# A change to a kernel

A Trainium2 kernel in Tile for eight cores. Each change is traced through the code before it is run; then its result is given, and at the end why.

## The inputs

From the reference program:

~~~python
kernel_name = 'mk_conv_attn_hybrid_d2_conv_nchw128_1196d4'
~~~

The reference program's inputs, by name, type and shape, before any split over the cores:

~~~text
x: bfloat16 [4, 128, 64, 64]
L0_conv_w_reduce: bfloat16 [32, 128]
L0_conv_b_reduce: bfloat16 [32]
L0_conv_w_span: bfloat16 [392, 32]
L0_conv_b_span: bfloat16 [392]
L1_attn_w_qkv: bfloat16 [384, 128]
L1_attn_w_proj: bfloat16 [128, 128]
L1_attn_b_proj: bfloat16 [128]
L1_ffn_sigma: bfloat16 [16]
L1_ffn_phi: bfloat16 [4096, 16]
L1_ffn_M_u: bfloat16 [4, 3, 128, 128]
L1_ffn_M_phi_plus: bfloat16 [4, 16, 128, 128]
L1_ffn_M_phi_minus: bfloat16 [4, 16, 128, 128]
L1_ffn_log_weights: bfloat16 [4]
L1_ffn_gumbel: bfloat16 [4]
~~~

## The kernel

This version passes the check below.

~~~python
import contextlib
import numpy as np
import ml_dtypes
import concourse.bass as bass
import concourse.tile as tile
from concourse import mybir
from concourse.libnrt import PhysicalAddress, logical_to_physical_core_id
from concourse.replica_groups import get_dma_mask_from_physical
from concourse.kernels.custom_comms.mesh import tile_mesh_alltoall_device
BF = mybir.dt.bfloat16
F32 = mybir.dt.float32
I32 = mybir.dt.int32
ALU = mybir.AluOpType
ACTF = mybir.ActivationFunctionType
AX = mybir.AxisListType
GROUPS = [list(range(8))]
def input_shard_spec():
    return {"x": (("core_a", "core_b"), None, None, None)}
def _bf(a):
    return np.ascontiguousarray(a).astype(ml_dtypes.bfloat16)
def _constants():
    p = np.arange(32)
    f1 = np.arange(32)
    f2 = np.arange(128)
    l = np.arange(128)
    al = 2 * np.pi * (f1[None, :] + 0.5) * p[:, None] / 64.0
    ca, sa = np.cos(al), np.sin(al)
    c = {}
    d1 = np.stack([ca, -sa], axis=1)
    c["d1"] = _bf(d1.reshape(32, 2, 8, 4).transpose(2, 0, 1, 3))
    db = np.zeros((4, 32, 4, 32, 2))
    for j in range(4):
        db[j, :, j, :, 0] = ca
        db[j, :, j, :, 1] = -sa
    c["db"] = _bf(db.transpose(0, 1, 3, 4, 2).reshape(128, 256))
    fr = f1[:, None] + 64.0 * f2[None, :] + 0.5
    th = 2 * np.pi * np.mod(fr[:, :, None] * l[None, None, :], 8192.0) / 8192.0
    C, S = np.cos(th), np.sin(th)
    F = np.zeros((8, 2, 64, 2, 4, 128, 3))
    Cx = C.reshape(8, 4, 128, 2, 64).transpose(0, 4, 3, 1, 2)
    Sx = S.reshape(8, 4, 128, 2, 64).transpose(0, 4, 3, 1, 2)
    F[:, 0, ..., 1] = Cx
    F[:, 0, ..., 2] = -Sx
    F[:, 0, ..., 0] = Sx
    F[:, 1, ..., 1] = Sx
    F[:, 1, ..., 2] = Cx
    F[:, 1, ..., 0] = -Cx
    c["F2"] = _bf(F.reshape(8, 128, 2 * 4 * 384))
    G = np.zeros((8, 128, 4, 2, 2, 64, 2))
    Cg = C.reshape(8, 4, 128, 2, 64).transpose(0, 2, 1, 3, 4)
    Sg = S.reshape(8, 4, 128, 2, 64).transpose(0, 2, 1, 3, 4)
    G[:, :, :, 0, :, :, 0] = Cg
    G[:, :, :, 0, :, :, 1] = Sg
    G[:, :, :, 1, :, :, 0] = -Sg
    G[:, :, :, 1, :, :, 1] = Cg
    c["G2"] = _bf(G.transpose(0, 1, 2, 3, 4, 6, 5).reshape(8, 128, 4 * 2 * 2 * 128))
    I1 = np.zeros((2, 8, 4, 2, 2, 32))
    caf = ca.T.reshape(8, 4, 32)
    saf = sa.T.reshape(8, 4, 32)
    for w in range(2):
        I1[w, :, :, 0, w, :] = caf / 4096.0
        I1[w, :, :, 1, w, :] = -saf / 4096.0
    I1 = I1.reshape(1, 128, 2, 32)
    mk = np.zeros((4, 1, 1, 32))
    for i in range(4):
        mk[i, ..., : 32 >> i] = 1.0
    c["I1"] = _bf((I1 * mk).reshape(4, 128, 64))
    sb = np.zeros((128, 128 * 3 + 256))
    sb[:, 0:128] = np.eye(128)
    sb[:, 128:256] = np.eye(128) - 1.0 / 128
    sb[:, 256:384] = 1.0 / 128
    q = np.arange(64)
    m = np.where(q[None, :] > q[:, None], -1.0e4 * 32**0.5, 0.0)
    sb[:, 384:448] = np.concatenate([m, m], 0)
    par = np.arange(128) % 64 % 2
    sb[:, 448] = 1.0 - 2.0 * par
    sb[:, 449] = (np.arange(128) // 16) % 2 == 0
    sb[:, 450] = (np.arange(128) // 16) % 2 == 1
    for t in range(3):
        sb[t, 452 + t] = 1.0
    sb[32, 460] = 1.0
    sb[96, 460] = 1.0
    sb[:, 464:468] = np.array([8.0, 9.0, 10.0, 11.0])[None, :]
    sb[:, 512:640] = 1.0
    c["sb"] = _bf(sb)
    ch = np.arange(128)
    c["z"] = np.zeros(16384, ml_dtypes.bfloat16)
    c["ga"] = (ch[:, None] // 4 == ch[None, :] // 4).astype(np.float32) / 4.0
    return c
def kernel(tc, ins, outs):
    nc = tc.nc
    cst = {k: nc.inline_tensor(v, "cst_" + k) for k, v in _constants().items()}
    pid = nc.partition_id()
    ph = pid % 2
    x_in, out = ins["x"], outs[0]
    load = {"a": 0.0, "d": 0.0}
    def evac(o, i, n, bf=False, eng=None):
        ca = 0.06 + n * 0.00083
        cd = 0.07 + n * (0.00052 if bf else 0.00104)
        if eng is None:
            eng = "a" if load["a"] + ca <= load["d"] + cd else "d"
        if eng == "a":
            load["a"] += ca
            return nc.scalar.copy(o, i)
        load["d"] += cd
        return nc.vector.tensor_copy(o, i)
    with contextlib.ExitStack() as es:
        P = es.enter_context(tc.tile_pool(name="persist", bufs=1))
        ps = es.enter_context(tc.tile_pool(name="psum", bufs=1, space=bass.MemoryType.PSUM))
        def one(name, tag="one", bufs=4):
            return ps.tile([128, 512], F32, tag=tag, bufs=bufs, name=name)
        def oneb(name, tag="one"):
            return ps.tile([128, 1024], BF, tag=tag, bufs=4, name=name)
        nc.scalar.preload_act_table_set("natural_log_exp_and_others")
        sbc = P.tile([128, 640], BF, name="sbc")
        ident = sbc[:, 0:128]
        cmat = sbc[:, 128:256]
        onesm = sbc[:, 256:384]
        cmask = sbc[:, 384:448]
        colf = P.tile([128, 20], F32, name="colf")
        sign = colf[:, 0:1]
        m0 = colf[:, 1:2]
        m1 = colf[:, 2:3]
        ga = P.tile([128, 128], F32, name="ga")
        lgt = P.tile([1, 2, 4], BF, name="lgt")
        XA = P.tile([128, 64, 32], BF, name="XA")
        PH = P.tile([128, 4, 256], BF, name="PH")
        PHh = P.tile([128, 4, 256], BF, name="PHh")
        F2 = P.tile([128, 2, 4, 384], BF, name="F2")
        G2 = P.tile([128, 4, 2, 2, 128], BF, name="G2")
        I1 = P.tile([128, 64], BF, name="I1")
        DB = P.tile([128, 256], BF, name="DB")
        A = P.tile([128, 128, 128], BF, name="A")
        wq = P.tile([128, 3, 128], BF, name="wq")
        wp = P.tile([128, 128], BF, name="wp")
        bcol = P.tile([128, 1], BF, name="bcol")
        bcf = P.tile([128, 1], F32, name="bcf")
        WT = P.tile([128, 4, 128], BF, name="WT")
        eps = P.tile([128, 1], F32, name="eps")
        nc.gpsimd.memset(eps[:], 1e-5)
        def rsqrt(o, i):
            nc.scalar.activation(o, i, ACTF.Ln, bias=eps[:, 0:1])
            nc.scalar.activation(o, o, ACTF.Exp, scale=-0.5)
        W1 = es.enter_context(tc.tile_pool(name="w1", bufs=1))
        Wt = {}
        def gen_tiles(q, pool):
            Wt[q] = pool.tile([128, 128, 128], BF, tag="W", name="W")
        def gen(q, i, narrow):
            f, hf = q // 2, q % 2
            if narrow:
                us = ((i, 0), (i + 1, 64))
                pws = [one("pwg", "w", 4) for _ in us]
                for j in range(4):
                    for (u, g), pw_ in zip(us, pws):
                        nc.tensor.matmul(
                            pw_[:, 128 * j : 128 * j + 128],
                            lhsT=A[g : g + 64, :, 4 * u + j],
                            rhs=PH[g : g + 64, f, 128 * hf : 128 * hf + 128],
                            start=True,
                            stop=True,
                            tile_position=(g, 0),
                        )
            else:
                us = ((i, 0),)
                pws = [one("pwg", "w", 4)]
                for j in range(4):
                    nc.tensor.matmul(
                        pws[0][:, 128 * j : 128 * j + 128],
                        lhsT=A[:, :, 4 * i + j],
                        rhs=PHh[:, f, 128 * hf : 128 * hf + 128],
                        start=True,
                        stop=True,
                    )
            for (u, g), pw_ in zip(us, pws):
                evac(Wt[q][:, :, 4 * u : 4 * u + 4], pw_[:].rearrange("p (e c) -> p c e", c=128), 512)
        fills = []
        def fill(n):
            for _ in range(n):
                if fills:
                    q, i = fills.pop(0)
                    fills.pop(0)
                    gen(q, i, True)
        with tc.tile_pool(name="stage0", bufs=1) as S0:
            xsb = S0.tile([128, 4096], BF, name="xsb")
            xd = x_in[:, :, :, :].rearrange("o c h w -> (o c) (h w)")
            for k in range(4):
                nc.sync.dma_start(xsb[:, 1024 * k : 1024 * k + 1024], xd[:, 1024 * k : 1024 * k + 1024])
            wsr = S0.tile([98, 4, 128], BF, name="wsr")
            nc.vector.memset(wsr[:], 0.0)
            wrr = S0.tile([128, 128], BF, name="wrr")
            nc.vector.memset(wrr[:], 0.0)
            nc.scalar.dma_start(sbc[:], cst["sb"][:, :])
            ws_in = ins["L0_conv_w_span"][:, :].rearrange("(t p) r -> p t r", p=98)
            bs_in = ins["L0_conv_b_span"][:].rearrange("(t p) -> p t", p=98)
            for o in (0, 64):
                nc.scalar.dma_start(wsr[:, :, o : o + 32], ws_in)
                nc.scalar.dma_start(wsr[:, :, o + 32 : o + 33], bs_in.unsqueeze(2))
            nc.scalar.dma_start(wrr[0:32, :], ins["L0_conv_w_reduce"][:, :])
            nc.scalar.dma_start(wrr[64:96, :], ins["L0_conv_w_reduce"][:, :])
            nc.gpsimd.dma_start(ga[:], cst["ga"][:, :])
            nc.gpsimd.dma_start(lgt[:, 0, :], ins["L1_ffn_log_weights"][:].unsqueeze(0))
            nc.gpsimd.dma_start(lgt[:, 1, :], ins["L1_ffn_gumbel"][:].unsqueeze(0))
            rb = S0.tile([128, 1], BF, name="rb")
            nc.gpsimd.memset(rb[:], 0.0)
            nc.sync.dma_start(rb[0:32, :], ins["L0_conv_b_reduce"][:].unsqueeze(1))
            nc.sync.dma_start(rb[64:96, :], ins["L0_conv_b_reduce"][:].unsqueeze(1))
            phi = S0.tile([32, 128, 16], BF, name="phi")
            nc.sync.dma_start(phi[:], ins["L1_ffn_phi"][:, :].rearrange("(p l) k -> p l k", p=32))
            d1 = S0.tile([32, 2, 4], BF, name="d1")
            nc.sync.dma_start(d1[:].rearrange("p a b -> p (a b)"), cst["d1"][bass.ds(pid, 1), :, :, :].rearrange("o p a b -> (o p) (a b)"))
            sg = S0.tile([128, 16], BF, name="sg")
            nc.sync.dma_start(sg[:], ins["L1_ffn_sigma"][:].partition_broadcast(128))
            nc.sync.dma_start(wq[:], ins["L1_attn_w_qkv"][:, :].rearrange("(t p) c -> p t c", p=128))
            nc.sync.dma_start(wp[:], ins["L1_attn_w_proj"][:, :])
            nc.sync.dma_start(bcol[:], ins["L1_attn_b_proj"][:].unsqueeze(1))
            nc.sync.dma_start(F2[:].rearrange("p a b c -> p (a b c)"), cst["F2"][bass.ds(pid, 1), :, :].rearrange("o p f -> (o p) f"))
            for g in (32, 96):
                nc.sync.dma_start(A[g : g + 32].rearrange("p a b -> p (a b)"), cst["z"][:].partition_broadcast(32))
            MG = S0.tile([128, 8, 16, 10, 10], BF, name="MG")
            flat = lambda ap: ap.rearrange("p g x a b -> p (g x a b)").bitcast(F32)
            nc.vector.memset(flat(MG[:, 0:2]), 0.0)
            nc.gpsimd.memset(flat(MG[:, 2:8]), 0.0)
            XP = S0.tile([128, 2, 38, 38], BF, name="XP")
            nc.gpsimd.memset(XP[:].rearrange("p t a b -> p (t a b)").bitcast(F32), 0.0)
            nc.vector.tensor_copy(colf[:], sbc[:, 448:468])
            pw1 = oneb("pw1")
            for t in range(4):
                nc.tensor.transpose(pw1[:, 98 * t : 98 * t + 98], wsr[:, t, :], ident[0:98, 0:98])
            wst = S0.tile([128, 8, 7, 7], BF, name="wst")
            nc.scalar.copy(wst[:].rearrange("p g a b -> p (g a b)"), pw1[:, 0:392])
            pw2 = oneb("pw2")
            nc.tensor.transpose(pw2[:, 0:128], wrr[:], ident)
            wrT = S0.tile([128, 128], BF, name="wrT", tag="wrr2")
            nc.scalar.copy(wrT[:], pw2[:, 0:128])
            with tc.manual_schedule(engines={mybir.EngineType.DVE, mybir.EngineType.Activation}):
                bst = S0.tile([128, 8, 6], F32, name="bst")
                for k in range(8):
                    nc.vector.bn_stats(bst[:, k, :], xsb[:, 512 * k : 512 * k + 512])
                mv = S0.tile([128, 2], F32, name="mv")
                nc.vector.bn_aggr(mv[:], bst[:].rearrange("p a b -> p (a b)"))
                st = S0.tile([128, 2], F32, name="st")
                nc.vector.tensor_copy(st[:, 0:1], mv[:, 0:1])
                nc.vector.scalar_tensor_tensor(st[:, 1:2], mv[:, 0:1], mv[:, 0:1], mv[:, 1:2], op0=ALU.mult, op1=ALU.add)
                pg = one("pg")
                nc.tensor.matmul(pg[:, 0:2], lhsT=ga[:], rhs=st[:], start=True, stop=True)
                gs = S0.tile([128, 2], F32, name="gs")
                nc.vector.tensor_copy(gs[:], pg[:, 0:2])
                gv = S0.tile([128, 3], F32, name="gv")
                nc.vector.tensor_tensor(gv[:, 0:1], gs[:, 0:1], gs[:, 0:1], op=ALU.mult)
                nc.vector.tensor_tensor(gv[:, 0:1], gs[:, 1:2], gv[:, 0:1], op=ALU.subtract)
                rsqrt(gv[:, 1:2], gv[:, 0:1])
                nc.vector.scalar_tensor_tensor(gv[:, 2:3], gs[:, 0:1], -1.0, gv[:, 1:2], op0=ALU.mult, op1=ALU.mult)
                xv = xsb[:].rearrange("c (p s q t) -> c s t p q", p=32, s=2, q=32, t=2)
                nc.scalar.activation(XP[:, 0, 3:35, 3:35], xv[:, bass.ds(ph, 1), 0, :, :].squeeze(1), ACTF.Identity, bias=gv[:, 2:3], scale=gv[:, 1:2])
                nc.vector.tensor_scalar(XP[:, 1, 3:35, 3:35], xv[:, bass.ds(ph, 1), 1, :, :].squeeze(1), gv[:, 1:2], gv[:, 2:3], op0=ALU.mult, op1=ALU.add)
                for g in (0, 4):
                    for px in range(16):
                        a, b = px // 4, px % 4
                        e_ = nc.vector if px % 4 == 3 else nc.gpsimd
                        e_.tensor_copy(MG[:, g : g + 4, px, a : a + 7, b : b + 7], wst[:, g : g + 4])
                rbf = S0.tile([128, 1], F32, name="rbf")
                nc.vector.tensor_tensor(rbf[:], rb[:], colf[:, 12:13], op=ALU.add)
                XCs = [S0.tile([128, 8, 38, 10], BF, tag="XC", bufs=2, name="XC") for _ in range(2)]
                def colblocks(t, e_):
                    for j in range(8):
                        e_.tensor_copy(XCs[t][:, j], XP[:, t, :, 4 * j : 4 * j + 10])
                colblocks(0, nc.vector)
                colblocks(1, nc.gpsimd)
                pp_ = one("pp")
                pp = S0.tile([128, 128], F32, name="pp")
                ppv = pp_[:, 0:128].rearrange("p (h f k) -> p h f k", h=2, k=16)
                for h in range(2):
                    for k in range(16):
                        for r in range(2):
                            nc.tensor.matmul(ppv[64 * r : 64 * r + 64, h, :, k], lhsT=phi[:, 64 * h : 64 * h + 64, k], rhs=d1[:, r, :], start=True, stop=True, tile_position=(0, 64 * r))
                RED = S0.tile([128, 2, 32, 32], BF, name="RED")
                for t in range(2):
                    for hh in range(2):
                        pr = one("pr")
                        nc.tensor.matmul(pr[:].rearrange("p (a b) -> p a b", b=32), lhsT=wrT[:], rhs=XP[:, t, 3 + 16 * hh : 19 + 16 * hh, 3:35], start=True, stop=True)
                        prv = pr[:].rearrange("p (a b) -> p a b", b=32)
                        if hh:
                            nc.scalar.activation(RED[:, t, 16 * hh : 16 * hh + 16, :], prv, ACTF.Identity, bias=rbf[:, 0:1])
                        else:
                            nc.vector.tensor_scalar(RED[:, t, 16 * hh : 16 * hh + 16, :], prv, rbf[:, 0:1], None, op0=ALU.add)
                nc.scalar.copy(pp[:], pp_[:, 0:128])
                lg = S0.tile([1, 4], F32, name="lg")
                nc.vector.tensor_tensor(lg[:], lgt[:, 0, :], lgt[:, 1, :], op=ALU.add)
                lm = S0.tile([1, 1], F32, name="lm")
                nc.vector.tensor_reduce(lm[:], lg[:], axis=AX.X, op=ALU.max)
                eq = S0.tile([1, 4], F32, name="eq")
                nc.vector.tensor_scalar(eq[:], lg[:], lm[:, 0:1], -8.0, op0=ALU.is_ge, op1=ALU.mult)
                nc.vector.tensor_tensor(eq[:], eq[:], colf[0:1, 16:20], op=ALU.add)
                sel = S0.tile([1, 1], F32, name="sel")
                nc.vector.tensor_reduce(sel[:], eq[:], axis=AX.X, op=ALU.min)
                seli = S0.tile([1, 1], I32, name="seli")
                nc.vector.tensor_copy(seli[:], sel[:])
            idx = nc.sync.value_load(seli[0:1, 0:1], min_val=0, max_val=3)
            for g in (0, 64):
                nc.sync.dma_start(A[g : g + 16].rearrange("p a b -> p (a b)"), ins["L1_ffn_M_phi_plus"][bass.ds(idx, 1), :, :, :].rearrange("o k d e -> (o k) (d e)"))
                nc.sync.dma_start(A[g + 16 : g + 32].rearrange("p a b -> p (a b)"), ins["L1_ffn_M_phi_minus"][bass.ds(idx, 1), :, :, :].rearrange("o k d e -> (o k) (d e)"))
                nc.sync.dma_start(A[g + 32 : g + 35].rearrange("p a b -> p (a b)"), ins["L1_ffn_M_u"][bass.ds(idx, 1), :, :, :].rearrange("o k d e -> (o k) (d e)"))
            nc.sync.dma_start(I1[:], cst["I1"][bass.ds(idx, 1), :, :].rearrange("o p f -> (o p) f"))
            XT = W1.tile([128, 128, 128], BF, tag="W", name="XT")[0:100]
            BAND = S0.tile([100, 8, 16, 128], BF, name="BAND")
            def patches(k):
                t, i = k // 8, k % 8
                px_ = oneb("px", "w")
                for j in range(8):
                    nc.tensor.transpose(px_[0:100, 128 * j : 128 * j + 128], XCs[t][:, j, 4 * i : 4 * i + 10, :].rearrange("c a b -> c (a b)"), ident)
                evac(XT[:, 8 * k : 8 * k + 8, :].rearrange("p a b -> p (a b)"), px_[0:100, :], 1024, bf=True)
            def bands(k):
                g, p4 = k // 4, k % 4
                pb = one("pb", "one", 4)
                rg = 64 * (k % 2)
                for j in range(4):
                    px = 4 * p4 + j
                    nc.tensor.matmul(
                        pb[0:100, 128 * j : 128 * j + 128].rearrange("p (t i j) -> p t i j", t=2, j=8),
                        lhsT=MG[rg : rg + 64, g, px, :, :].rearrange("p a b -> p (a b)"),
                        rhs=RED[rg : rg + 64, :, :, :].rearrange("p t (i a) (j b) -> p a b t i j", a=4, b=4)[:, p4, j],
                        start=True,
                        stop=True,
                        tile_position=(rg, 0),
                    )
                evac(BAND[:, g, 4 * p4 : 4 * p4 + 4, :].rearrange("p a b -> p (a b)"), pb[0:100, :], 512)
            xav = XA[:].rearrange("c (q t) p -> c t p q", t=2)
            def mixing(po, ip, t, qs, part=(0, 16)):
                pov = po[:].rearrange("p (g i a q) -> p g i a q", g=2, i=2, a=4)
                for i2 in range(2):
                    for j in range(8):
                        if not part[0] <= 8 * i2 + j < part[1]:
                            continue
                        blk = 64 * t + (2 * ip + i2) * 8 + j
                        for q in qs:
                            nc.tensor.matmul(
                                pov[32 * q : 32 * q + 32, :, i2, :, 4 * j : 4 * j + 4],
                                lhsT=XT[:, blk, 32 * q : 32 * q + 32],
                                rhs=BAND[:, 2 * q : 2 * q + 2, :, blk].rearrange("p g (a b) -> p g a b", b=4),
                                start=True,
                                stop=True,
                                tile_position=(0, 32 * q),
                            )
            def extract(po, ip, t):
                tmp = S0.tile([128, 8, 32], F32, name="tmp", bufs=3)
                pv = po[:].rearrange("p (g r q) -> p g r q", g=2, q=32)
                xo = xv[:, bass.ds(ph, 1), t, 8 * ip : 8 * ip + 8, :].squeeze(1)
                xa = xav[:, t, 8 * ip : 8 * ip + 8, :]
                nc.vector.scalar_tensor_tensor(tmp[:], pv[:, 0], m0, xo, op0=ALU.mult, op1=ALU.add)
                load["d"] += 0.4
                if t:
                    nc.vector.scalar_tensor_tensor(xa, pv[:, 1], m1, tmp[:], op0=ALU.mult, op1=ALU.add)
                    load["d"] += 0.4
                else:
                    tm2 = S0.tile([128, 8, 32], F32, name="tm2", bufs=3)
                    nc.scalar.activation(tm2[:], pv[:, 1], ACTF.Copy, scale=m1)
                    nc.gpsimd.tensor_tensor(xa, tmp[:], tm2[:], op=ALU.add)
                    load["a"] += 0.3
            load["a"] = load["d"] = 0.0
            with tc.manual_schedule(engines={mybir.EngineType.PE}):
                for k in range(8):
                    patches(k)
                    for b_ in range(4 * k, 4 * k + 4):
                        bands(b_)
                def both(ip, t):
                    po = one("po")
                    mixing(po, ip, t, range(4))
                    extract(po, ip, t)
                for ip in range(4):
                    patches(8 + 2 * ip)
                    both(ip, 0)
                    patches(9 + 2 * ip)
                    if ip:
                        both(ip - 1, 1)
                both(3, 1)
            nc.gpsimd.dma_start(DB[:], cst["db"][:, :])
            nc.gpsimd.dma_start(G2[:].rearrange("p a b c d -> p (a b c d)"), cst["G2"][bass.ds(pid, 1), :, :].rearrange("o p f -> (o p) f"))
            pw3 = oneb("pw3")
            for t in range(3):
                nc.tensor.transpose(pw3[:, 128 * t : 128 * t + 128], wq[:, t, :], ident)
            nc.tensor.transpose(pw3[:, 384:512], wp[:], ident)
            nc.scalar.copy(WT[:].rearrange("p a b -> p (a b)"), pw3[:, 0:512])
            nc.gpsimd.tensor_copy(bcf[:], bcol[:])
            sgf = S0.tile([128, 16], F32, name="sgf")
            nc.vector.tensor_scalar(sgf[:], sg[:], 1.0e-19, None, op0=ALU.max)
            nc.scalar.activation(sgf[:], sgf[:], ACTF.Ln)
            nc.scalar.activation(sgf[:], sgf[:], ACTF.Exp, scale=0.25)
            PL = S0.tile([128, 8, 128], BF, name="PL")
            nc.gpsimd.memset(PL[:], 0.0)
            nc.vector.tensor_tensor(PL[:, :, 0:16], pp[:, 0:128].rearrange("p (h k) -> p h k", k=16), sgf[:].unsqueeze(1).to_broadcast([128, 8, 16]), op=ALU.mult)
            nc.vector.tensor_scalar(PL[:, :, 16:32], PL[:, :, 0:16], sign, None, op0=ALU.mult)
            nc.vector.tensor_copy(PL[:, 0:4, 32:35], sbc[:, 452:455].unsqueeze(1).to_broadcast([128, 4, 3]))
            nc.vector.tensor_copy(PL[:, :, 64:99], PL[:, :, 0:35])
            F2v = F2[:].rearrange("p h f (n c) -> p h f n c", c=3)
            for f in range(4):
                pf = one("pf")
                for h in range(2):
                    nc.tensor.matmul(pf[:, 0:256].rearrange("p (n c) -> p n c", c=2), lhsT=PL[:, 4 * h + f, :], rhs=F2v[:, h, f, :, 1:3], start=(h == 0), stop=(h == 1))
                evac(PH[:, f, :], pf[:, 0:256], 256)
            nc.gpsimd.tensor_scalar(PHh[:], PH[:], 0.5, None, op0=ALU.mult)
        W2 = es.enter_context(tc.tile_pool(name="w2", bufs=1, reuse_waits="tile"))
        RP = es.enter_context(tc.tile_pool(name="recv", bufs=1, reuse_waits="tile"))
        TF = RP.tile([128, 64, 32], BF, name="TF")
        RECV = RP.tile([128, 8, 512], BF, tag="RECV", name="RECV")
        with tc.tile_pool(name="attn", bufs=1, reuse_waits="tile") as S1:
            XAf = XA[:].rearrange("c w p -> c (w p)")
            XN = S1.tile([128, 32, 64], BF, name="XN")
            QK = S1.tile([128, 2, 32, 64], BF, name="QK")
            VX = S1.tile([128, 32, 4, 33], BF, name="VX")
            nc.gpsimd.memset(VX[:], 1.0)
            OT = S1.tile([128, 2048], BF, name="OT")
            OTv = OT[:].rearrange("c (w p) -> c w p", p=32)
            v3 = lambda ap: ap.rearrange("c (p w) -> c p w", w=64)
            def front(rd, hw):
                rows = slice(16 * rd + 8 * hw, 16 * rd + 8 * hw + 8)
                xs = XA[:, :, rows].rearrange("c w p -> c p w")
                xn = XN[:, rows, :]
                pc = one("pc")
                nc.tensor.matmul(v3(pc[:]), lhsT=cmat, rhs=xs, start=True, stop=True)
                sq = S1.tile([128, 512], BF, name="sq", bufs=3)
                nc.scalar.activation(sq[:], pc[:], ACTF.Square)
                yield 1
                pvv = one("pvv")
                nc.tensor.matmul(pvv[:], lhsT=onesm, rhs=sq[:], start=True, stop=True)
                rs = S1.tile([128, 512], F32, name="rs", bufs=2)
                rsqrt(rs[:], pvv[:])
                nc.vector.tensor_tensor(xn, v3(pc[:]), v3(rs[:]), op=ALU.mult)
                load["a"] += 1.4
                load["d"] += 0.6
                yield 2
                for t in range(2):
                    pq = one("pq")
                    nc.tensor.matmul(v3(pq[:]), lhsT=WT[:, t, :], rhs=xn, start=True, stop=True)
                    evac(QK[:, t, rows, :], v3(pq[:]), 512)
                yield 1
            def values(rd, k):
                pvx = one("pvx")
                for j in range(4):
                    w = 16 * rd + 4 * k + j
                    for z in (0, 64):
                        nc.tensor.matmul(pvx[z : z + 64, 128 * j : 128 * j + 128], lhsT=XN[:, w, :], rhs=WT[:, 2, :], start=True, stop=True, tile_position=(0, z))
                w = 16 * rd + 4 * k
                evac(VX[:, w : w + 4, :, 0:32], pvx[:].rearrange("p (w h d) -> p w h d", h=4, d=32), 512)
                yield 0
            PEs, PTs, OSs = {}, {}, {}
            def scores(rd, h):
                if h == 0:
                    PEs[rd] = S1.tile([128, 8, 4, 64], BF, name="PE_", bufs=2)
                psx = one("psx")
                bank = psx[:].rearrange("p (a k) -> p a k", k=64)
                nc.tensor.matmul(bank, lhsT=ident, rhs=cmask.unsqueeze(1).to_broadcast([128, 8, 64]), start=True, stop=True)
                for pr_ in range(8):
                    for wi in range(2):
                        w = 16 * rd + 2 * pr_ + wi
                        nc.tensor.matmul(
                            bank[64 * wi : 64 * wi + 64, pr_, :],
                            lhsT=QK[32 * h : 32 * h + 32, 0, w, :],
                            rhs=QK[32 * h : 32 * h + 32, 1, w, :],
                            start=False,
                            stop=True,
                            skip_group_check=True,
                            tile_position=(32 * h, 64 * wi),
                        )
                nm = S1.tile([128, 8], BF, name="nm", bufs=4)
                nc.vector.tensor_reduce(nm[:], bank, axis=AX.X, op=ALU.max, negate=True)
                yield 1
                nc.tensor.matmul(bank, lhsT=ident, rhs=nm[:].unsqueeze(2).to_broadcast([128, 8, 64]), start=False, stop=True, skip_group_check=True)
                nc.scalar.activation(PEs[rd][:, :, h, :], bank, ACTF.Exp, scale=float(32**-0.5))
                load["a"] += 0.5
                load["d"] += 0.6
                yield 1
            def probs(rd, c2):
                if c2 == 0:
                    PTs[rd] = S1.tile([128, 8, 2, 128], BF, name="PT", bufs=2)
                    OSs[rd] = S1.tile([128, 8, 2, 2, 32], BF, name="OS", bufs=2)
                ptp = oneb("ptp")
                for j in range(8):
                    pr_, hp = 4 * c2 + j // 2, j % 2
                    nc.tensor.transpose(ptp[:, 128 * j : 128 * j + 128], PEs[rd][:, pr_, 2 * hp : 2 * hp + 2, :].rearrange("p a b -> p (a b)"), ident)
                evac(PTs[rd][:, 4 * c2 : 4 * c2 + 4].rearrange("p a b c -> p (a b c)"), ptp[:], 1024, bf=True)
                yield 1
            def mix(rd, c2, hq):
                PT, OS = PTs[rd], OSs[rd]
                pou = one("pou")
                pouv = pou[:, 0:264].rearrange("p (a h d) -> p a h d", a=4, d=33)
                for pr4 in range(4):
                    pr_ = 4 * c2 + pr4
                    for wi in range(2):
                        w = 16 * rd + 2 * pr_ + wi
                        for hp in range(2):
                            nc.tensor.matmul(
                                pouv[64 * wi : 64 * wi + 64, pr4, hp, :],
                                lhsT=PT[64 * hq : 64 * hq + 64, pr_, hp, 64 * wi : 64 * wi + 64],
                                rhs=VX[64 * hq : 64 * hq + 64, w, 2 * hp + hq, :],
                                start=True,
                                stop=True,
                                tile_position=(64 * hq, 64 * wi),
                            )
                rc = S1.tile([128, 4, 2, 1], F32, name="rc", bufs=2)
                nc.vector.reciprocal(rc[:], pouv[:, :, :, 32:33])
                nc.vector.tensor_tensor(OS[:, 4 * c2 : 4 * c2 + 4, :, hq, :], pouv[:, :, :, 0:32], rc[:].to_broadcast([128, 4, 2, 32]), op=ALU.mult)
                load["d"] += 0.45
                yield 1
            def back(rd):
                OS = OSs[rd]
                pot = oneb("pot")
                for j in range(8):
                    nc.tensor.transpose(pot[:, 128 * j : 128 * j + 128], OS[:, j].rearrange("p a b c -> p (a b c)"), ident)
                evac(OTv[:, :, 16 * rd : 16 * rd + 16].rearrange("c w p -> c p w"), pot[:].rearrange("c (p w) -> c p w", w=64), 1024)
                yield 1
            U = S1.tile([128, 16, 128], BF, name="U")
            A1 = S1.tile([128, 64, 64], BF, name="A1")
            SEND = S1.tile([128, 8, 512], BF, name="SEND")
            def proj(k):
                pt3 = one("pt3")
                tf = TF[:, 16 * k : 16 * k + 16, :].rearrange("c w p -> c (w p)")
                nc.tensor.matmul(pt3[:], lhsT=WT[:, 3, :], rhs=OT[:, 512 * k : 512 * k + 512], start=True, stop=True)
                nc.vector.scalar_tensor_tensor(tf, pt3[:], bcf[:, 0:1], XAf[:, 512 * k : 512 * k + 512], op0=ALU.add, op1=ALU.add)
                load["d"] += 0.6
                yield 1
                pt2 = oneb("pt2")
                for j in range(4):
                    nc.tensor.transpose(pt2[:, 128 * j : 128 * j + 128], tf[:, 128 * j : 128 * j + 128], ident)
                b6 = S1.tile([128, 4, 6], F32, name="b6", bufs=2)
                m2 = S1.tile([128, 4, 2], F32, name="m2", bufs=2)
                rr = S1.tile([128, 4, 1], F32, name="rr", bufs=2)
                mr = S1.tile([128, 4, 1], F32, name="mr", bufs=2)
                for j in range(4):
                    nc.vector.bn_stats(b6[:, j, :], pt2[:, 128 * j : 128 * j + 128])
                for j in range(4):
                    nc.vector.bn_aggr(m2[:, j, :], b6[:, j, :])
                rsqrt(rr[:], m2[:, :, 1:2])
                nc.vector.scalar_tensor_tensor(mr[:], m2[:, :, 0:1], -1.0, rr[:], op0=ALU.mult, op1=ALU.mult)
                load["d"] += 1.6
                for j in range(4):
                    if j % 2:
                        nc.vector.tensor_scalar(U[:, 4 * k + j, :], pt2[:, 128 * j : 128 * j + 128], m2[:, j, 0:1], rr[:, j, 0:1], op0=ALU.subtract, op1=ALU.mult)
                        load["d"] += 0.2
                    else:
                        nc.scalar.activation(U[:, 4 * k + j, :], pt2[:, 128 * j : 128 * j + 128], ACTF.Identity, bias=mr[:, j, 0:1], scale=rr[:, j, 0:1])
                        load["a"] += 0.25
                yield 3
                for k2 in (2 * k, 2 * k + 1):
                    pa = one("pa")
                    for j in range(2):
                        nc.tensor.matmul(pa[:, 256 * j : 256 * j + 256], lhsT=U[:, 2 * k2 + j, :], rhs=DB[:], start=True, stop=True)
                    evac(A1[:, :, 8 * k2 : 8 * k2 + 8].rearrange("p f (i j) -> p i f j", j=4), pa[:].rearrange("p (i f j) -> p i f j", i=2, j=4), 512)
                    yield 1
            def pack(k):
                pa2 = oneb("pa2")
                for j in range(8):
                    nc.tensor.transpose(pa2[:, 128 * j : 128 * j + 128], A1[:, 16 * k + 2 * j : 16 * k + 2 * j + 2, :].rearrange("d r w -> d (r w)"), ident)
                evac(SEND[:, 2 * k : 2 * k + 2, :].rearrange("p a b -> p (a b)"), pa2[:], 1024, bf=True)
                yield 0
            tasks = []
            for rd in range(2):
                for hw in range(2):
                    tasks.append((f"f{rd}{hw}", [], front(rd, hw)))
            for rd in range(2):
                fr = [f"f{rd}0", f"f{rd}1"]
                for h in range(4):
                    tasks.append((f"s{rd}{h}", fr, scores(rd, h)))
                for k in range(4):
                    tasks.append((f"v{rd}{k}", fr, values(rd, k)))
                sr = [f"s{rd}{h}" for h in range(4)]
                for c2 in range(2):
                    tasks.append((f"p{rd}{c2}", sr, probs(rd, c2)))
                for c2 in range(2):
                    for hq in range(2):
                        tasks.append((f"m{rd}{c2}{hq}", [f"p{rd}{c2}"] + [f"v{rd}{k}" for k in (2 * c2, 2 * c2 + 1)], mix(rd, c2, hq)))
                tasks.append((f"b{rd}", [f"m{rd}{i}{j}" for i in range(2) for j in range(2)], back(rd)))
            for k in range(4):
                tasks.append((f"j{k}", ["b0", "b1"], proj(k)))
            for k in range(4):
                tasks.append((f"k{k}", [f"j{i}" for i in range(4)], pack(k)))
            def run(tasks, width):
                done, active, todo = set(), [], list(tasks)
                due = [0.0]
                while active or todo:
                    for t in list(todo):
                        if len(active) >= width:
                            break
                        if all(d in done for d in t[1]):
                            active.append(t)
                            todo.remove(t)
                    t = active.pop(0)
                    try:
                        n = next(t[2])
                        active.append(t)
                        due[0] += n * 0.45
                        fill(int(due[0]))
                        due[0] -= int(due[0])
                    except StopIteration:
                        done.add(t[0])
            gen_tiles(0, W1)
            gen_tiles(1, W2)
            fills.extend((q, i) for q in range(2) for i in range(32))
            with tc.manual_schedule(engines={mybir.EngineType.PE}):
                run(tasks, 3)
            tile_mesh_alltoall_device(tc, RECV[:], SEND[:], replica_groups=GROUPS)
            with tc.manual_schedule(engines={mybir.EngineType.PE}):
                fill(64)
        W3 = es.enter_context(tc.tile_pool(name="w3", bufs=1, reuse_waits="tile"))
        pools = [W1, W2, W3]
        with tc.tile_pool(name="spec", bufs=1, reuse_waits="tile") as S2:
            US = S2.tile([128, 4, 128, 4, 3], BF, name="US")
            YS = S2.tile([128, 4, 128, 8], BF, name="YS")
            SEND2 = S2.tile([128, 8, 512], BF, name="SEND2")
            later = []
            def turn(f):
                YT = S2.tile([128, 8, 128], BF, name="YT", bufs=2)
                pyt = oneb("pyt")
                for j in range(8):
                    nc.tensor.transpose(pyt[:, 128 * j : 128 * j + 128], YS[:, f, :, j], ident)
                evac(YT[:].rearrange("p a b -> p (a b)"), pyt[:], 1024, bf=True)
                yield
                yield
                for bb in range(2):
                    pi = one("pi")
                    for j in range(4):
                        b, h = 2 * bb + j // 2, j % 2
                        for r in range(2):
                            nc.tensor.matmul(pi[:, 128 * j : 128 * j + 128], lhsT=YT[:, 2 * b + r, :], rhs=G2[:, f, r, h, :], start=(r == 0), stop=(r == 1))
                    evac(SEND2[:, 4 * bb : 4 * bb + 4, 128 * f : 128 * f + 128], pi[:].rearrange("p (a b) -> p a b", a=4), 512)
                    yield
            with tc.manual_schedule(engines={mybir.EngineType.PE}):
                for f in range(4):
                    for b in range(4):
                        pu = one("pu")
                        for h in range(2):
                            nc.tensor.matmul(pu[:, 0:384], lhsT=RECV[:, 2 * b + h, 128 * f : 128 * f + 128], rhs=F2[:, h, f, :], start=(h == 0), stop=(h == 1))
                        evac(US[:, f, :, b, :], pu[:, 0:384].rearrange("p (n c) -> p n c", c=3), 384)
                made = []
                def more():
                    n = len(made)
                    q, i = 2 + n // 32, n % 32
                    if i == 0:
                        gen_tiles(q, pools[q % 3])
                    if (n // 4) % 2 < 1:
                        for k in range(4):
                            gen(q, i + k, False)
                    else:
                        gen(q, i, True)
                        gen(q, i + 2, True)
                    made.extend(range(4))
                for q in range(8):
                    f, hf = q // 2, q % 2
                    py = one("py")
                    for i in range(16):
                        while len(made) < min(192, (16 * q + i + 1) * 12 / 7):
                            more()
                        W = Wt[q]
                        for n in range(4 * i, 4 * i + 4):
                            n2 = 64 * hf + n
                            o = py[:, 8 * n : 8 * n + 8].rearrange("p (b r) -> p b r", r=2)
                            nc.tensor.matmul(o, lhsT=W[:, 2 * n, :], rhs=US[:, f, n2, :, 1:3], start=True, stop=False)
                            nc.tensor.matmul(o, lhsT=W[:, 2 * n + 1, :], rhs=US[:, f, n2, :, 0:2], start=False, stop=True)
                        if later and i >= 2:
                            try:
                                next(later[0])
                            except StopIteration:
                                later.pop(0)
                    evac(YS[:, f, 64 * hf : 64 * hf + 64, :].rearrange("p a b -> p (a b)"), py[:], 512)
                    if hf:
                        later.append(turn(f))
                for t in later:
                    for _ in t:
                        pass
            RECV2 = RP.tile([128, 8, 512], BF, tag="RECV", name="RECV2")
            tile_mesh_alltoall_device(tc, RECV2[:], SEND2[:], replica_groups=GROUPS)
        with tc.tile_pool(name="fin", bufs=1, reuse_waits="tile") as S3:
            T2 = S3.tile([128, 32, 128], BF, name="T2")
            R2v = RECV2[:].rearrange("e s (f w) -> e w (s f)", w=64)
            for k in range(4):
                pz = oneb("pz")
                for j in range(8):
                    for z in range(2):
                        nc.tensor.transpose(pz[64 * z : 64 * z + 64, 128 * j : 128 * j + 128], R2v[:, 16 * k + 2 * j + z], ident, tile_position=(0, 64 * z))
                evac(T2[:, 8 * k : 8 * k + 8, :].rearrange("p a b -> p (a b)"), pz[:], 1024, bf=True)
            FO = S3.tile([128, 32, 64], BF, name="FO")
            I1v = I1[:].rearrange("k (z p) -> k z p", p=32)
            root = nc.dram_tensor("root", [4, 128, 32, 2, 64], BF)
            rv = root[:, :, :, :, :].rearrange("b c p s w -> b s c p w")
            with tc.collective(replica_groups=GROUPS, shared_outs=[root[:, :, :, :, :]], sems=4) as cc:
                for k in range(4):
                    pr = slice(8 * k, 8 * k + 8)
                    pw_ = one("pfin")
                    for j in range(32):
                        nc.tensor.matmul(pw_[:, 16 * j : 16 * j + 16].rearrange("e (z p) -> e z p", p=8), lhsT=T2[:, j, :], rhs=I1v[:, :, pr], start=True, stop=True)
                    nc.vector.tensor_tensor(
                        FO[:, pr, :].rearrange("e p w -> e w p"),
                        pw_[:].rearrange("e (w p) -> e w p", p=8),
                        TF[:, :, pr],
                        op=ALU.add,
                    )
                    nc.sync.dma_start(rv[0, 0][:, pr, :], FO[:, pr, :])
                for arm in tc.SwitchCoreId([mybir.EngineType.Pool]):
                    rank = arm.logical % 8
                    home = arm.logical - rank
                    def route(a, b):
                        pa = [logical_to_physical_core_id(home + r, arm.node_id_4) for r in (a, b)]
                        return PhysicalAddress.from_phys(pa[1], node_id=arm.node_id_4), get_dma_mask_from_physical(pa[0], pa[1])
                    if rank == 0:
                        cc.wait_entry_barrier(synchronizes=[])
                        n = sum(bin(route(r, 0)[1]).count("1") for r in range(1, 8))
                        for k in range(4):
                            cc.wait_inc(cc.sems[k], n, acquire=[root[:, :, 8 * k : 8 * k + 8, :, :]])
                    else:
                        dst, mask = route(rank, 0)
                        for k in range(4):
                            cc.remote_dma(
                                rv[rank // 2, rank % 2][:, 8 * k : 8 * k + 8, :],
                                FO[:, 8 * k : 8 * k + 8, :],
                                remote_sem=cc.sems[k],
                                pid=dst.pnc,
                                routing_id=dst.rid,
                                dma_engine_mask=mask,
                            )
            ov = out[:, :, :, :].rearrange("b c (p s) w -> b c p (s w)", s=2)
            with tc.If(pid == 0):
                for k in range(4):
                    pr = slice(8 * k, 8 * k + 8)
                    nc.sync.dma_start(ov[:, :, pr, :], root[:, :, pr, :, :].rearrange("b c p s w -> b c p (s w)"))
~~~

## The check

Each version is built for the chip and then run in the instruction-level simulator with its race detector on. The run must end, and the outputs must be finite and agree with the reference within bounds. A version can fail by a data race, a semaphore race, a deadlock, NaN or inf, wrong values, a read of memory that it has not written, or a refusal by the build. The simulator fills memory that was never written with NaN and refuses most reads of bytes that still belong to an earlier tile. Tile gives a tile its slot at its first write; tiles of one tag take their slots in the order in which the code first writes them, while other ready work may be reordered; a deadlock over slots is found when the kernel is built. The race detector takes semaphore waits and drains, with what follows from them, as order. Queue order serves between TensorE's matmuls and transposes, except in the row-tile case below; on another engine it does not order a compute instruction's write after an earlier compute instruction's read, whatever the distance. It also counts as data races, when nothing orders them, two engines on one PSUM bank and 32-partition quadrant, reads included; two matmuls from different row tiles of one tiling mode into one bank and quadrant; and two Pool instructions in which different Q7 cores both read or both write the same 16 partitions, the cores being counted from each operand's start partition. A wait on an engine's compute instruction covers its earlier compute instructions. Most reads of SBUF or PSUM bytes last written under another tensor's name are refused, padding included.

## Change 1, to the kernel above

~~~diff
--- before.py
+++ after.py
@@ -28,11 +28,12 @@
     c = {}
     d1 = np.stack([ca, -sa], axis=1)
     c["d1"] = _bf(d1.reshape(32, 2, 8, 4).transpose(2, 0, 1, 3))
-    db = np.zeros((4, 32, 4, 32, 2))
-    for j in range(4):
-        db[j, :, j, :, 0] = ca
-        db[j, :, j, :, 1] = -sa
-    c["db"] = _bf(db.transpose(0, 1, 3, 4, 2).reshape(128, 256))
+    db = np.zeros((2, 8, 16, 32, 2, 8))
+    for rd in range(2):
+        for j in range(8):
+            db[rd, j, :, :, 0, j] = ca[16 * rd : 16 * rd + 16]
+            db[rd, j, :, :, 1, j] = -sa[16 * rd : 16 * rd + 16]
+    c["db"] = _bf(db.reshape(2, 128, 512).transpose(1, 0, 2).reshape(128, 1024))
     fr = f1[:, None] + 64.0 * f2[None, :] + 0.5
     th = 2 * np.pi * np.mod(fr[:, :, None] * l[None, None, :], 8192.0) / 8192.0
     C, S = np.cos(th), np.sin(th)
@@ -129,7 +130,7 @@
         F2 = P.tile([128, 2, 4, 384], BF, name="F2")
         G2 = P.tile([128, 4, 2, 2, 128], BF, name="G2")
         I1 = P.tile([128, 64], BF, name="I1")
-        DB = P.tile([128, 256], BF, name="DB")
+        DB = P.tile([128, 2, 512], BF, name="DB")
         A = P.tile([128, 128, 128], BF, name="A")
         wq = P.tile([128, 3, 128], BF, name="wq")
         wp = P.tile([128, 128], BF, name="wp")
@@ -373,7 +374,7 @@
                     if ip:
                         both(ip - 1, 1)
                 both(3, 1)
-            nc.gpsimd.dma_start(DB[:], cst["db"][:, :])
+            nc.gpsimd.dma_start(DB[:].rearrange("p a b -> p (a b)"), cst["db"][:, :])
             nc.gpsimd.dma_start(G2[:].rearrange("p a b c d -> p (a b c d)"), cst["G2"][bass.ds(pid, 1), :, :].rearrange("o p f -> (o p) f"))
             pw3 = oneb("pw3")
             for t in range(3):
@@ -400,16 +401,14 @@
             nc.gpsimd.tensor_scalar(PHh[:], PH[:], 0.5, None, op0=ALU.mult)
         W2 = es.enter_context(tc.tile_pool(name="w2", bufs=1, reuse_waits="tile"))
         RP = es.enter_context(tc.tile_pool(name="recv", bufs=1, reuse_waits="tile"))
-        TF = RP.tile([128, 64, 32], BF, name="TF")
+        TF = RP.tile([128, 2, 64, 16], BF, name="TF")
         RECV = RP.tile([128, 8, 512], BF, tag="RECV", name="RECV")
         with tc.tile_pool(name="attn", bufs=1, reuse_waits="tile") as S1:
-            XAf = XA[:].rearrange("c w p -> c (w p)")
             XN = S1.tile([128, 32, 64], BF, name="XN")
             QK = S1.tile([128, 2, 32, 64], BF, name="QK")
             VX = S1.tile([128, 32, 4, 33], BF, name="VX")
             nc.gpsimd.memset(VX[:], 1.0)
-            OT = S1.tile([128, 2048], BF, name="OT")
-            OTv = OT[:].rearrange("c (w p) -> c w p", p=32)
+            OT = S1.tile([128, 2, 64, 16], BF, name="OT")
             v3 = lambda ap: ap.rearrange("c (p w) -> c p w", w=64)
             def front(rd, hw):
                 rows = slice(16 * rd + 8 * hw, 16 * rd + 8 * hw + 8)
@@ -506,21 +505,22 @@
                 pot = oneb("pot")
                 for j in range(8):
                     nc.tensor.transpose(pot[:, 128 * j : 128 * j + 128], OS[:, j].rearrange("p a b c -> p (a b c)"), ident)
-                evac(OTv[:, :, 16 * rd : 16 * rd + 16].rearrange("c w p -> c p w"), pot[:].rearrange("c (p w) -> c p w", w=64), 1024)
+                evac(OT[:, rd].rearrange("c w p -> c p w"), pot[:].rearrange("c (p w) -> c p w", w=64), 1024)
                 yield 1
             U = S1.tile([128, 16, 128], BF, name="U")
             A1 = S1.tile([128, 64, 64], BF, name="A1")
             SEND = S1.tile([128, 8, 512], BF, name="SEND")
             def proj(k):
+                rd, ws = k // 2, slice(32 * (k % 2), 32 * (k % 2) + 32)
                 pt3 = one("pt3")
-                tf = TF[:, 16 * k : 16 * k + 16, :].rearrange("c w p -> c (w p)")
-                nc.tensor.matmul(pt3[:], lhsT=WT[:, 3, :], rhs=OT[:, 512 * k : 512 * k + 512], start=True, stop=True)
-                nc.vector.scalar_tensor_tensor(tf, pt3[:], bcf[:, 0:1], XAf[:, 512 * k : 512 * k + 512], op0=ALU.add, op1=ALU.add)
+                tf = TF[:, rd, ws, :]
+                nc.tensor.matmul(pt3[:], lhsT=WT[:, 3, :], rhs=OT[:, rd, ws, :].rearrange("c w p -> c (w p)"), start=True, stop=True)
+                nc.vector.scalar_tensor_tensor(tf, pt3[:].rearrange("c (w p) -> c w p", p=16), bcf[:, 0:1], XA[:, ws, 16 * rd : 16 * rd + 16], op0=ALU.add, op1=ALU.add)
                 load["d"] += 0.6
                 yield 1
                 pt2 = oneb("pt2")
                 for j in range(4):
-                    nc.tensor.transpose(pt2[:, 128 * j : 128 * j + 128], tf[:, 128 * j : 128 * j + 128], ident)
+                    nc.tensor.transpose(pt2[:, 128 * j : 128 * j + 128], tf[:, 8 * j : 8 * j + 8, :].rearrange("c w p -> c (w p)"), ident)
                 b6 = S1.tile([128, 4, 6], F32, name="b6", bufs=2)
                 m2 = S1.tile([128, 4, 2], F32, name="m2", bufs=2)
                 rr = S1.tile([128, 4, 1], F32, name="rr", bufs=2)
@@ -540,12 +540,12 @@
                         nc.scalar.activation(U[:, 4 * k + j, :], pt2[:, 128 * j : 128 * j + 128], ACTF.Identity, bias=mr[:, j, 0:1], scale=rr[:, j, 0:1])
                         load["a"] += 0.25
                 yield 3
-                for k2 in (2 * k, 2 * k + 1):
-                    pa = one("pa")
-                    for j in range(2):
-                        nc.tensor.matmul(pa[:, 256 * j : 256 * j + 256], lhsT=U[:, 2 * k2 + j, :], rhs=DB[:], start=True, stop=True)
-                    evac(A1[:, :, 8 * k2 : 8 * k2 + 8].rearrange("p f (i j) -> p i f j", j=4), pa[:].rearrange("p (i f j) -> p i f j", i=2, j=4), 512)
-                    yield 1
+            def dft(m):
+                pa = one("pa")
+                for rd in range(2):
+                    nc.tensor.matmul(pa[:], lhsT=U[:, 8 * rd + m, :], rhs=DB[:, rd, :], start=(rd == 0), stop=(rd == 1))
+                evac(A1[:, :, 8 * m : 8 * m + 8], pa[:].rearrange("p (f j) -> p f j", j=8), 512)
+                yield 0
             def pack(k):
                 pa2 = oneb("pa2")
                 for j in range(8):
@@ -569,10 +569,12 @@
                     for hq in range(2):
                         tasks.append((f"m{rd}{c2}{hq}", [f"p{rd}{c2}"] + [f"v{rd}{k}" for k in (2 * c2, 2 * c2 + 1)], mix(rd, c2, hq)))
                 tasks.append((f"b{rd}", [f"m{rd}{i}{j}" for i in range(2) for j in range(2)], back(rd)))
+                for k in (2 * rd, 2 * rd + 1):
+                    tasks.append((f"j{k}", [f"b{rd}"], proj(k)))
+            for m in range(8):
+                tasks.append((f"d{m}", [f"j{m // 4}", f"j{2 + m // 4}"], dft(m)))
             for k in range(4):
-                tasks.append((f"j{k}", ["b0", "b1"], proj(k)))
-            for k in range(4):
-                tasks.append((f"k{k}", [f"j{i}" for i in range(4)], pack(k)))
+                tasks.append((f"k{k}", [f"d{m}" for m in range(8)], pack(k)))
             def run(tasks, width):
                 done, active, todo = set(), [], list(tasks)
                 due = [0.0]
@@ -588,7 +590,7 @@
                         n = next(t[2])
                         active.append(t)
                         due[0] += n * 0.45
-                        fill(int(due[0]))
+                        fill(min(int(due[0]), len(fills) // 2 - 4))
                         due[0] -= int(due[0])
                     except StopIteration:
                         done.add(t[0])
@@ -596,7 +598,7 @@
             gen_tiles(1, W2)
             fills.extend((q, i) for q in range(2) for i in range(32))
             with tc.manual_schedule(engines={mybir.EngineType.PE}):
-                run(tasks, 3)
+                run(tasks, 4)
             tile_mesh_alltoall_device(tc, RECV[:], SEND[:], replica_groups=GROUPS)
             with tc.manual_schedule(engines={mybir.EngineType.PE}):
                 fill(64)
@@ -690,7 +692,7 @@
                     nc.vector.tensor_tensor(
                         FO[:, pr, :].rearrange("e p w -> e w p"),
                         pw_[:].rearrange("e (w p) -> e w p", p=8),
-                        TF[:, :, pr],
+                        TF[:, k // 2, :, 8 * (k % 2) : 8 * (k % 2) + 8],
                         op=ALU.add,
                     )
                     nc.sync.dma_start(rv[0, 0][:, pr, :], FO[:, pr, :])
~~~

### Trace

1. The hunks in order.
   - `_constants`: `c["db"]` goes from (128, 256) to (128, 1024), holding one block of 512 columns per `rd`.
   - `DB` becomes `[128, 2, 512]`, and its Pool-queue load is flattened to match.
   - `TF` and `OT` become `[128, 2, 64, 16]`; `XAf` and `OTv` go.
   - `back` evacuates to `OT[:, rd]`.
   - `proj` takes `rd, ws` and reads `XA[:, ws, 16*rd : 16*rd+16]`; its DFT loop goes.
   - New `dft(m)`: PSUM tag "one", two accumulating matmuls, writes `A1[:, :, 8m:8m+8]`.
   - Task list: `j` follows its own `b{rd}`, `d0`..`d7` are added, `k` waits for all `d`.
   - `fill` is capped by `len(fills) // 2 - 4`.
   - `run(tasks, 3)` becomes `run(tasks, 4)`.
   - The final add reads `TF[:, k // 2, :, 8*(k%2) : 8*(k%2)+8]`.

2. Constant and `DB`. `db.reshape(2, 128, 512)`: rows are 8 w × 16 p, columns are 32 f × 2 × 8 j, so 512. `transpose(1, 0, 2).reshape(128, 1024)` puts `rd` outermost in the columns, and `DB[:, rd, :]` picks that block. Shapes match in the load.
   Space is close enough to add in bytes.
   - Persistent tiles: about 57,400 (`A` 32,768, `F2` 6,144, `G2` 4,096, `XA` 4,096, `PH` and `PHh` 4,096, `DB` now 2,048, the rest about 4,200).
   - `W1` and `W2`: 65,536. `TF` and `RECV`: 12,288.
   - "attn": `XN` 4,096, `QK` 8,192, `VX` 8,448, `OT` 4,096, `U` 4,096, `A1` 8,192, `SEND` 8,192, `sq` 3,072, `rs` 4,096, `PE_` 8,192, `PT` 8,192, `OS` 4,096, small ones about 600, so about 73,600.
   The sum is about 208,800. The Trainium skill's SBUF page gives about 208 KiB usable, 212,992 bytes. It fits with about 4 KB spare.

3. `OT` and `TF` layout. Does `proj(k)` read what `back` wrote? `back(rd)` writes the whole of `OT[:, rd]` as (w, p). `proj(0)` reads `rd = 0`, w 0..31; `proj(1)` w 32..63; `proj(3)` `rd = 1`, w 32..63. Each depends on `b{rd}`, so the bytes are written under the same name. One contiguous run of 32 × 16 = 512 feeds the matmul. `XA[:, ws, 16*rd:...]` has the shape 32 × 16 of `pt3` as rearranged. These agree.

4. `U` and `dft`. `U[:, 4k+j]` holds the transpose of `tf[:, 8j:8j+8, :]`: partitions are 8 w × 16 p. With k = 2rd + half, 4k + j = 8rd + (4·half + j), so `U[:, 8*rd + m]` is w 8m..8m+7. For m = 0 the deps are `j0`, `j2`; for m = 5 they are `j1`, `j3`, the writers of `U` slots 5 and 13; m = 7 likewise takes 7 and 15. The accumulation is `start=(rd == 0)` then `stop=(rd == 1)` over the whole bank, one group per bank, no other matmul in that tile. Output columns (f, r, j) match `pa` as `p (f j)` with 64 × 8. `A1[:, :, 8m:8m+8]` covers 0..63 over eight trips, and `pack` waits for all eight. Values hold here.

5. Final add. Rows `pr` = 8k..8k+7 lie in half k // 2 at offset 8(k % 2). k = 0: half 0, 0..7; k = 3: half 1, 8..15. Shape (64, 8) matches `pw_` as (w, p). Correct.

6. `fill` cap. `fill(n)` pops pairs; `len(fills) // 2 - 4` starts at 28 and reaches 0, after which `range` is empty. Four pairs remain for `fill(64)`, which stops when the list is empty. All 64 units of `Wt[0]` and `Wt[1]` are still generated.

7. `run(tasks, 4)`. How many "one" slots can be held at once? `one` and `oneb` both use tag "one" with 4 buffers, one bank each; the "w" tag takes the other 4 of the 8 banks, and fills use "w" only. The first four entries of `tasks` are `f00`, `f01`, `f10`, `f11`, each with deps `[]`. At the first trip the admission loop `if len(active) >= width: break` now lets all four in.
   - Trip 1: `f00` runs to `yield 1`: matmul into `pc`, then Square. `pc` has slot 0.
   - Trip 2: `f01`, its own `pc`, slot 1.
   - Trip 3: `f10`, slot 2.
   - Trip 4: `f11`, slot 3.
   - Trip 5: `f00` again: `pvv = one("pvv")`, whose first write is `nc.tensor.matmul(pvv[:], lhsT=onesm, rhs=sq[:], ...)`. It is the fifth tile of the tag.

8. Does some earlier `pc` come free before that write? The last reader of `pc` is `nc.vector.tensor_tensor(xn, v3(pc[:]), v3(rs[:]), op=ALU.mult)`, after the second yield. It reads `rs`, written by `rsqrt(rs[:], pvv[:])`, which reads that same front's `pvv`. So `f00`'s `pc` is released only after `f00`'s `pvv` is written. The `pc` of `f01`, `f10` and `f11` are released only after their own `pvv` tiles, which come later in the tag's order and on the PE queue. All four slots are held by tiles waiting on the fifth.

9. Could reordering or a fill break this? `with tc.manual_schedule(engines={mybir.EngineType.PE})` keeps the matmuls as written, and the tag's first writes follow code order. `fill` after each trip touches only "w" tiles and `Wt`, so it frees no "one" slot. Square frees nothing, since `pc` has a later reader. With width 3 the same walk gives three `pc` plus `pvv` in the fourth slot; `pvv` is released by the Ln, so that one runs. With width 4 the cycle has no exit.

10. Later places: `scores` holds one bank across its yield, `proj` allocates `pt2` after `pt3` is read, `dft` holds none across a yield. None adds a cycle of its own at width 4.

11. Weighing. The layout, DFT and capping edits close. Space fits. The cycle at the fifth "one" tile is fixed by program order, so it occurs on every schedule, and it is met while slots are allocated at build, before any data moves. The forecast is a deadlock over PSUM slots between the four `pc` tiles and `f00`'s `pvv`.

Verdict before the run: it deadlocks (chance of passing: 3 in 100).

### Result

The version deadlocked.

~~~text
concourse.bass_interp.DeadlockException: Deadlock detected!
Tile pvv_1370 (needed by I-1371, InstMatmult from kernel.py::423) is waiting for a slot of tag 'one' of pool 'psum' (bufs=4); all of that tag's slots are held by pc_1342, pc_1346, pc_1350, pc_1366.
Tile sq_1368 (needed by I-1369, InstActivation from kernel.py::420) is waiting for a slot of tag 'sq' (without tag= or offset=, a tile's tag is its name) of pool 'attn' (bufs=3); all of that tag's slots are held by sq_1344, sq_1348, sq_1352.
If the tiles on a line above must be live at the same time, raise bufs= for their tag or give some of them another tag.
Core 0, ins I-1373, InstActivation from kernel.py::143 deadlocked waiting for instruction I-1371, InstMatmult from kernel.py::423 to complete in instruction I-1373
Core 0, ins I-1374, InstActivation from kernel.py::144 deadlocked waiting for instruction I-1373, InstActivation from kernel.py::143 to complete in instruction I-1374
Core 0, ins I-1375, InstTensorTensor from kernel.py::426 deadlocked waiting for instruction I-1374, InstActivation from kernel.py::144 to complete in instruction I-1375
Core 0, ins I-1378, InstMatmult from kernel.py::156 deadlocked waiting for instruction I-1371, InstMatmult from kernel.py::423 to start in instruction I-1378
Core 0, ins I-1379, InstMatmult from kernel.py::156 deadlocked waiting for instruction I-1378, InstMatmult from kernel.py::156 to start in instruction I-1379
Core 0, ins I-1380, InstMatmult from kernel.py::156 deadlocked waiting for instruction I-1379, InstMatmult from kernel.py::156 to start in instruction I-1380
Core 0, ins I-1381, InstMatmult from kernel.py::156 deadlocked waiting for instruction I-1378, InstMat
~~~

## Trying a fix

Steps 7 and 8 found it: pc_1342, pc_1346, pc_1350 and pc_1366 hold all four slots, pvv_1370 is the fifth tile. The message adds sq_1368, the fourth Square, behind three sq slots. The fault is `run(tasks, 4)`; PSUM has no spare bank, so width 3 must return.

~~~diff
--- before.py
+++ after.py
@@ -599,5 +599,5 @@
             fills.extend((q, i) for q in range(2) for i in range(32))
             with tc.manual_schedule(engines={mybir.EngineType.PE}):
-                run(tasks, 4)
+                run(tasks, 3)
             tile_mesh_alltoall_device(tc, RECV[:], SEND[:], replica_groups=GROUPS)
             with tc.manual_schedule(engines={mybir.EngineType.PE}):
~~~

At width 3, at most two other tasks hold a bank across a yield while a front holds `pc` and takes `pvv`: four slots suffice, and three `sq` do too. Gating only `f11` would leave its `pc` beside three `psx` tiles. The early `proj` and the `dft` tasks hold no bank that needs later PE work. Space stays near 208,800 of about 212,800 bytes. A fault hidden in the new layout is the remaining risk, and a small one. Chance of passing: 88 in 100.

The patched version passed the check.

The pass confirms that width 3 breaks the cycle and that the kept layout, `DB`, `dft` and fill-cap edits hold together; no hunk was tested alone, and the version was not run on a chip. The patch cures the fault for the check and gives up the fourth task in flight. "width 3 must return" is too strong: by the code, width 4 with `f11` after `f00` and all other tasks after the four fronts would also do, untested.

## Why change 1 failed

A `pc` is freed only after the multiply that reads `rs`, and `rs` comes from the same front's `pvv`, so when a front comes to its `pvv`, a slot of tag "one" must be free, or be freed by work that does not wait for that `pvv`. Four tasks that each hold a `psx` need no such slot, since their next step takes no new tile of that tag. The rule comes from the code's reads and from slots being given in code order. Before the change `run(tasks, 3)` protected these lines: three `pc` left one slot, which a `pvv` took and the Ln released.

On a chip. The build stops while the instructions are being ordered, so no program exists and nothing reaches a chip.

The trace in hindsight. The forecast was right, and steps 7 and 8 decided it. Step 8 is false in "after the second yield": the `tensor_tensor` on `pc` stands after `yield 1` and before `yield 2`, so after the first. Step 7's "the fifth tile of the tag" holds only within `run`; `pw1`, `pf` and others used the tag before. Step 7 also passed over `sq`, which has `bufs=3`; step 2 had counted that tile as 3,072 bytes. Step 6 is false in saying that the cap reaches 0 and that four pairs remain: the yields of all the tasks sum to 62, and 62 × 0.45 = 27.9, so `run` fills 27 pairs, the cap ends at 1 without ever binding, and five pairs remain for `fill(64)`. Its conclusion that all 64 units are generated still holds. The deadlock left the layout and DFT arguments unsettled; the patched version keeps those edits and passed.

To carry over. When a change raises the number of interleaved tasks, count the PSUM slots that each task holds across a yield and add the one its next step takes, then check that a slot of the tag is free for it or that some holder can be freed without that step.
